# A change to a kernel

A Trainium2 kernel in raw Bass. Each change is traced through the code before it is run; then its result is given, and at the end why.

## The inputs

The reference program's inputs, by name, type and shape:

~~~text
x: float32 [32, 128, 128]
ctx_1024: float32 [32, 77, 128]
L0_attn_Wq: float32 [1024, 128]
L0_attn_Wk: float32 [1024, 128]
L0_attn_Wv: float32 [1024, 128]
L0_attn_Wg: float32 [8, 128]
L0_attn_bg: float32 [8]
L0_attn_Wdl: float32 [96, 128]
L0_attn_Lparam: float32 [8, 12]
L0_attn_Wo: float32 [128, 1024]
L0_attn_ln_g: float32 [128]
L0_attn_ln_b: float32 [128]
L0_xattn_Wq: float32 [128, 128]
L0_xattn_bq: float32 [128]
L0_xattn_Wk: float32 [128, 128]
L0_xattn_bk: float32 [128]
L0_xattn_Wv: float32 [128, 128]
L0_xattn_bv: float32 [128]
L0_xattn_Wo: float32 [128, 128]
L0_xattn_bo: float32 [128]
L0_ffn_norm_weight: float32 [128]
L0_ffn_gate_w: float32 [8, 128]
L0_ffn_w1: float32 [8, 256, 128]
L0_ffn_b1: float32 [8, 256]
L0_ffn_w2: float32 [8, 128, 256]
L0_ffn_b2: float32 [8, 128]
L1_attn_Wqkv: float32 [384, 128]
L1_attn_Wout: float32 [128, 128]
L1_attn_Wpos: float32 [16, 4]
L1_attn_coeffs: float32 [4, 101]
L1_xattn_ln_gamma: float32 [128]
L1_xattn_ln_beta: float32 [128]
L1_xattn_w_q: float32 [128, 1024]
L1_xattn_w_kv: float32 [128, 2048]
L1_xattn_w_out: float32 [1024, 128]
L1_xattn_b_out: float32 [128]
L1_xattn_gate: float32 [1]
L1_ffn_router_w: float32 [16, 128]
L1_ffn_gate_up_proj: float32 [16, 128, 256]
L1_ffn_down_proj: float32 [16, 128, 128]
L1_ffn_shared_gate_w: float32 [512, 128]
L1_ffn_shared_up_w: float32 [512, 128]
L1_ffn_shared_down_w: float32 [128, 512]
~~~

## The kernel

This version passes the check below. Parts that the changes do not touch are left out, as marked.

~~~python
from collections import namedtuple
from contextlib import ExitStack
import numpy as np
import concourse.bass as bass
from concourse import mybir
F32 = mybir.dt.float32
BF16 = mybir.dt.bfloat16
U32 = mybir.dt.uint32
I32 = mybir.dt.int32
ALU = mybir.AluOpType
ACT = mybir.ActivationFunctionType
AX = mybir.AxisListType
P = 128
BATCH = 32
T = 128
D = 128
M = 77
G = 4
GROUPS = BATCH // G
GT = G * T
# ... lines 21 to 34 left out
        self.engine, self.semaphore, self.i, self.per_group, self.links = engine, semaphore, i, per_group, 0
# ... lines 36 to 56 left out
        self.bank = ctx.enter_context(nc.psum_tensor("bank", [P, 8, 512], F32))
# ... lines 58 to 77 left out
    def __init__(self, core, sbuf, name, eps=LN_EPS):
        self.core, self.nc, self.eps = core, core.nc, eps
# ... lines 80 to 133 left out
        self.core, self.loads, self.landed, self.count = core, [], {}, {}
# ... lines 135 to 148 left out
TB = P // LEVELS
NB = T // TB
SMALL = H1 + LEVELS * H1
HALF = NB // 2 * H1 * TB
PAIR = G * H1
# ... lines 154 to 165 left out
def decay_constants():
# ... lines 167 to 170 left out
    spread = np.broadcast_to(of_head[:, None, :, None], (PAIR, NB // 2, H1, TB)).reshape(PAIR, HALF)
# ... lines 172 to 189 left out
def stage1(nc, core, w, a, scratch, bias_dram, waits, following):
    with ExitStack() as local:
# ... lines 192 to 217 left out
        sums = sbuf("s1_sums", [P, T])
        stationary = sbuf("s1_chosen_rows", [P, 2, G, T])
        moving = sbuf("s1_spread_rows", [P, 2, HALF])
        decay = sbuf("s1_decay", [P, 2, HALF])
        weight = sbuf("s1_weight", [P, 2, HALF])
        aT = sbuf("s1_aT", [P, 2, H1, T])
        sem = core.plain_semaphore
# ... lines 225 to 261 left out
        x_ready = sem("s1_x_ready")
        filled = sem("s1_filled")
        drained = sem("s1_drained")
        bank = core.bank
        LEVEL, SCORE, OUT = 2, 4, 6
        waits.update(x_of=lambda engine, g: engine.wait_ge(x_ready, g + 1),
# ... lines 268 to 277 left out
        def take(*user):
            place[user] = len(place)
# ... lines 280 to 285 left out
        for step in range(FIRST, LAST):
# ... lines 287 to 297 left out
            if group_at(step, SOFT) is not None:
                take("sums", group_at(step, SOFT))
# ... lines 300 to 361 left out
        def _(pool):
# ... lines 363 to 381 left out
            def operands_of(g):
                pool.wait_ge(drained, place["sums", g] + 1)
# ... lines 384 to 388 left out
                for half in range(2):
                    rows = slice(2 * half * PAIR, (2 * half + 1) * PAIR)
                    t = slice(half * (T // 2), (half + 1) * (T // 2))
                    shape = [PAIR, NB // 2, H1, TB]
                    nc.gpsimd.tensor_tensor(
                        moving[rows, g % 2, :].rearrange("p (a h b) -> p a h b", h=H1, b=TB),
                        sums[rows, t].rearrange("p (a b) -> p a b", b=TB).unsqueeze(2).to_broadcast(shape),
                        w.s1_minus_head[rows, :].unsqueeze(1).unsqueeze(3).to_broadcast(shape),
                        ALU.mult).then_inc(operands_ready, 1)
                    pool.wait_ge(operands_ready, 4 * g + half + 1)
                for half in range(2):
                    rows = slice((2 * half + 1) * PAIR, (2 * half + 2) * PAIR)
                    nc.gpsimd.tensor_tensor(
                        stationary[rows, g % 2, :, :], sums[rows, :].unsqueeze(1).to_broadcast([PAIR, G, T]),
                        w.s1_of_batch[rows, :].unsqueeze(2).to_broadcast([PAIR, G, T]),
                        ALU.mult).then_inc(operands_ready, 1)
                    pool.wait_ge(operands_ready, 4 * g + half + 3)
# ... lines 406 to 412 left out
            def add_to_x(g):
# ... lines 414 to 421 left out
                nc.gpsimd.tensor_tensor(x, x, z[:, :, :], ALU.add).then_inc(x_ready, 1)
# ... lines 423 to 427 left out
            nc.gpsimd.affine_select(out=core.ident[:, :], in_=core.ident[:, :], compare_op=ALU.not_equal, fill=1.0, base=0,
# ... lines 429 to 445 left out
        def _(act):
# ... lines 447 to 492 left out
            def keep_sums(g):
                act.wait_ge(filled, place["sums", g] + 1)
                if g:
                    act.wait_ge(operands_ready, 4 * g)
                nc.scalar.copy(sums[:, :], bank[:, ring_bank("sums", g), 0:T]).then_inc(drained, 1)
# ... lines 498 to 544 left out
        def _(dve):
# ... lines 546 to 581 left out
            def soft_of(g):
                dve.wait_ge(log_ready, g + 1)
                if g:
                    dve.wait_ge(filled, place["sums", g - 1] + 1)
# ... lines 586 to 627 left out
            def z_of(g):
                dve.wait_ge(rstd2_ready, g + 1)
                if g:
                    dve.wait_ge(x_ready, g)
# ... lines 632 to 662 left out
        def _(pe):
            def fill(*user):
                if place[user] >= len(RINGED):
                    pe.wait_ge(drained, place[user] - len(RINGED) + 1)
                return ring_bank(*user)
# ... lines 668 to 674 left out
            def flip_xn(g):
                into = fill("xnT", g)
# ... lines 677 to 683 left out
            def small_of(g):
                into = fill("small", g)
# ... lines 686 to 692 left out
            def sums_of(g):
                into = fill("sums", g)
                pe.wait_ge(rates_ready, g + 1)
                nc.tensor.matmul(bank[:, into, 0:T], rates[:, :, :].rearrange("p r c -> p (r c)"), w.upto[:, :], start=True, stop=True).then_inc(filled, 1)
            def query_of(b, c):
                into = fill("q", b, c)
# ... lines 699 to 703 left out
            def value_of(b, c):
                into = fill("v", b, c)
# ... lines 706 to 708 left out
            def logdecay_of(b):
                g, n = b // G, b % G
                pe.wait_ge(operands_ready, 4 * (g + 1))
                into = [fill("decay", b, j) for j in range(2)]
                for j in range(2):
                    rows = slice(2 * j * PAIR, 2 * (j + 1) * PAIR)
                    nc.tensor.matmul(bank[:, into[j], :], stationary[rows, g % 2, n, :], moving[rows, g % 2, :],
# ... lines 716 to 745 left out
            def filters():
                into = fill("filtered", 0)
# ... lines 748 to 750 left out
            def head_bias():
                into = fill("by_head", 0)
# ... lines 753 to 755 left out
            def flip_bias(k):
                into = fill("bias", k)
                pe.wait_ge(bias_landed, 32)
                half, first = k // 2, 4 * (k % 2)
                nc.tensor.matmul(bank[:, into, :], w.flip[:, :],
                                 reversed_bias[half][:, first:first + 4, :].rearrange("p h t -> p (h t)"), start=True,
# ... lines 762 to 798 left out
H = 16
# ... lines 800 to 805 left out
    def __init__(self, core, sbuf, name, keys, bias=None, shares=False):
        self.core, self.nc, self.keys, self.bias, self.shares = core, core.nc, keys, bias, shares
# ... lines 808 to 885 left out
LANE = P // LANES
# ... lines 887 to 901 left out
def narrow_attention(nc, core, w, s, t, before, stack, ctxT_dram=None, bias=None):
# ... lines 903 to 907 left out
    def folded(weight, first, columns):
        return weight[:, :, :].rearrange("p h d -> p (h d)")[:, first:first + columns]
# ... lines 910 to 928 left out
    sem = core.plain_semaphore
# ... lines 930 to 955 left out
    x_ready = sem(s + "_x_ready")
    bank = core.bank
# ... lines 958 to 961 left out
    def take(*user):
        place[user] = len(place)
# ... lines 964 to 1163 left out
    def by_vector(dve, piece, following=None):
# ... lines 1165 to 1216 left out
        def add_to_x(b):
# ... lines 1218 to 1221 left out
            nc.vector.tensor_tensor(x, bank[:, WORK, OUT], x, ALU.add).then_inc(x_ready, 1)
# ... lines 1223 to 1258 left out
    def by_tensor(pe, piece, following=None):
        def fill(*user):
            if place[user] >= len(FLIPS):
                pe.wait_ge(drained, place[user] - len(FLIPS) + 1)
            return flip_bank(*user)
        def fold_bias():
            into = fill("bias", 0)
            pe.wait_ge(bv_ready, 1)
            nc.tensor.matmul(bank[:, into, 0:D], bv_wide[:, :], t["o"][:, :], start=True, stop=True).then_inc(filled, 1)
        def flip_xn(g):
            into = fill("xn", g)
# ... lines 1270 to 1273 left out
        def project_k(g):
            into = fill("k", g)
# ... lines 1276 to 1281 left out
        def project_q(g):
            into = fill("q", g)
# ... lines 1284 to 1286 left out
        def project_v(g):
            into = fill("v", g)
# ... lines 1289 to 1292 left out
        def scores_of(b):
# ... lines 1294 to 1299 left out
            for r in range(LANES):
                rows = slice(LANE * r, LANE * (r + 1))
                last = nc.tensor.matmul(bank[:, SCORE + r, 0:LANES * keys],
                                        qT[rows, b % G * T:(b % G + 1) * T],
                                        own[rows, b % 2, :, :].rearrange("p j m -> p (j m)"), start=True,
                                        stop=True, tile_position=(LANE * r, 0))
            last.then_inc(scored, 1)
        def flip_p(b, part):
            pe.wait_ge(exp_ready, 2 * b + part + 1)
            for q in (2 * part, 2 * part + 1):
                into = fill("p", b, q)
# ... lines 1311 to 1314 left out
        def weigh(b):
            pe.wait_ge(drained, max(place["p", b, 3], place["v", b // G]) + 1)
            pe.wait_ge(ones_ready, 1)
            if b:
                pe.wait_ge(x_ready, b)
# ... lines 1320 to 1330 left out
        def output_of(b):
            pe.wait_ge(o_ready, b + 1)
            if b:
                pe.wait_ge(x_ready, b)
# ... lines 1335 to 1415 left out
    after = After(x_of=lambda engine, g: engine.wait_ge(x_ready, G * (g + 1)),
                  memory=lambda engine: engine.wait_ge(x_ready, BATCH), score_banks=None, work_bank=None,
# ... lines 1418 to 1440 left out
FLIGHTS = 4
# ... lines 1442 to 1454 left out
def stage3(nc, core, w, a, sorted_dram, done_dram, regions_cleared, before, stack):
# ... lines 1456 to 1482 left out
    sums = sbuf("sums", [P, E3])
    running = sbuf("running", [P, SORTED + 1, E3], BF16)
    earlier = sbuf("earlier", [P, P], BF16)
# ... lines 1486 to 1494 left out
    rows = tokens[:, 0:FLIGHTS, :, :].rearrange("p f n d -> p (f n) d")
# ... lines 1496 to 1498 left out
    def sem(name):
        return core.ctx.enter_context(nc.semaphore("s3_" + name))
# ... lines 1501 to 1528 left out
    gathered = [sem(f"gathered{k}") for k in range(2)]
# ... lines 1530 to 1533 left out
    x_ready = sem("x_ready")
    added = sem("added")
    bank = core.bank
# ... lines 1537 to 1540 left out
    def take(*user):
        turn[user] = len(turn)
# ... lines 1543 to 1551 left out
    take("rows", 0)
    take("rows", 1)
    for q in range(QUADS3):
        if q + 2 < QUADS3:
            take("rows", q + 2)
# ... lines 1557 to 1587 left out
    def by_sync(sp):
# ... lines 1589 to 1591 left out
        def load(q):
            for n in range(q * G, (q + 1) * G, 2):
                pair = nc.sync.value_load(pairs_index[0:1, n // 2:n // 2 + 1], min_val=0, max_val=ALL_ROWS ** 2 - 1)
                for k, tile in enumerate((pair & (ALL_ROWS - 1), pair >> ALL_ROWS.bit_length() - 1)):
                    sp.dma_start(rows[:, (n + k) % (FLIGHTS * G), :],
# ... lines 1597 to 1602 left out
        for q in range(QUADS3):
            if q + FLIGHTS < QUADS3:
                sp.wait_ge(filled, turn["rows", q] + 1)
# ... lines 1606 to 1611 left out
    def by_gpsimd(pool, piece, following=None):
# ... lines 1613 to 1641 left out
        def add_total(g):
# ... lines 1643 to 1645 left out
            nc.gpsimd.tensor_tensor(x, x, total[:, g % 2, :, :], ALU.add).then_inc(x_ready, 1)
# ... lines 1647 to 1677 left out
    def gather(pool, step):
# ... lines 1679 to 1688 left out
        for k in range(2):
            nc.gpsimd.indirect_dma_start(
                out=rows[:, j % 2 * 2 * G + 2 * n + k, :], out_offset=None, in_=done_dram[:, :],
                in_offset=bass.IndirectOffsetOnAxis(ap=done_index[:, b, k:k + 1], axis=0)).then_inc(gathered[j % 2], 16)
    def add_results(dve, g):
        j = g - DENSE
        dve.wait_ge(gathered[j % 2], (j // 2 + 1) * G * 2 * 16)
        dve.wait_ge(x_normed, GROUPS)
        for k in range(2):
            if k:
                dve.wait_ge(added, 2 * j + 1)
            for n in range(G):
                x = core.x[:, g * G + n, :]
                last = nc.vector.scalar_tensor_tensor(
                    out=x, in0=rows[:, j % 2 * 2 * G + 2 * n + k, :], scalar=share[:, g * G + n, k:k + 1], in1=x,
# ... lines 1704 to 1706 left out
    def by_scalar(act, piece, following=None):
# ... lines 1708 to 1749 left out
        def keep_offset(g):
            act.wait_ge(filled, turn["offset", g] + 1)
            if g >= 2:
                act.wait_ge(x_ready, g - 1)
# ... lines 1754 to 1768 left out
        def keep_rows(q):
            act.wait_ge(filled, turn["rows", q] + 1)
            if q >= 2:
                act.wait_ge(hidden_done, CHUNKS * UNITS3 + q - 1)
            nc.scalar.activation(rowsT[:, q % 2, :], bank[:, turn_bank("rows", q), :], ACT.Copy,
# ... lines 1774 to 1826 left out
    def by_vector(dve, piece, following=None):
# ... lines 1828 to 1839 left out
        def route(g):
# ... lines 1841 to 1860 left out
            if g >= DENSE:
# ... lines 1862 to 1864 left out
                link(nc.vector.tensor_reduce(sums[:, :], chosen[:, tens, :].rearrange("p n e -> p e n"), AX.X, ALU.add))
                if j == 0:
                    dve.wait_ge(constants_ready, 1)
                nc.vector.tensor_tensor(running[:, j + 1, :], running[:, j, :], sums[:, :],
# ... lines 1869 to 2000 left out
    def by_tensor(pe, piece, following=None):
        def fill(*user):
            if turn[user] >= 2:
                pe.wait_ge(drained, turn[user] - 1)
            return turn_bank(*user)
        def flip_tokens(g):
            into = fill("xnT", g)
# ... lines 2008 to 2011 left out
        def logits_of(g):
            into = fill("logits", g)
# ... lines 2014 to 2018 left out
        def flip_combine(g):
            into = fill("ahead or combine", g)
# ... lines 2021 to 2025 left out
        def count_ahead(g):
            into, j = fill("ahead or combine", g), g - DENSE
# ... lines 2028 to 2038 left out
        def count_all():
            into = fill("counts", 0)
# ... lines 2041 to 2043 left out
        def offset_of(g):
            into = fill("offset", g)
# ... lines 2046 to 2072 left out
        def flip_rows(q):
            into = fill("rows", q)
            pe.wait_ge(rows_landed[q % FLIGHTS], (q // FLIGHTS + 1) * G * 16)
            for n in range(G):
                last = nc.tensor.transpose(bank[:, into, n * T:(n + 1) * T], rows[:, (q * G + n) % (FLIGHTS * G), :],
# ... lines 2078 to 2082 left out
        def hidden_of_tiles(q, owned):
            pe.wait_ge(drained, turn["rows", q] + 1)
# ... lines 2085 to 2092 left out
        def flip_hidden(q):
            pe.wait_ge(gelu_ready, q + 1)
            for c in range(CHUNKS):
                into = fill("hidden", q, c)
# ... lines 2097 to 2196 left out
    def x_of(engine, g):
        if g < DENSE:
            engine.wait_ge(x_ready, g + 1)
# ... lines 2200 to 2202 left out
    after = After(x_of=x_of, memory=lambda engine: engine.wait_ge(core.set_back, 1),
                  score_banks=lambda pe: pe.wait_ge(biased, QUADS3),
                  work_bank=lambda pe: pe.wait_ge(out_used, LAST), gather=gather)
# ... lines 2206 to 2212 left out
    before = row[None, :] - np.arange(TAPS)[:, None]
# ... lines 2214 to 2227 left out
class Ring:
# ... lines 2229 to 2232 left out
    def take(self, *user):
        self.place[user] = len(self.place)
    def bank(self, *user):
        return RING + self.place[user] % RINGS
    def fill(self, pe, *user):
        if self.place[user] >= RINGS:
            pe.wait_ge(self.drained, self.place[user] - RINGS + 1)
        return self.bank(*user)
# ... lines 2241 to 2253 left out
def stage5(nc, core, w, ctxT_dram, route, x_from):
    with ExitStack() as local:
# ... lines 2256 to 2276 left out
        sem = core.plain_semaphore
# ... lines 2278 to 2301 left out
        x_ready = sem("s5_x_ready")
        bank = core.bank
        ring = route.ring
        take, ring_bank, place, filled, drained = ring.take, ring.bank, ring.place, ring.filled, ring.drained
# ... lines 2306 to 2438 left out
        def _(dve):
# ... lines 2440 to 2488 left out
            def add_to_x(b):
# ... lines 2490 to 2492 left out
                nc.vector.tensor_tensor(x, bank[:, OUT, 0:D], x, ALU.add).then_inc(x_ready, 1)
                if b % G == G - 1:
                    dve.wait_ge(x_ready, b + 1)
# ... lines 2496 to 2528 left out
        def _(pe):
# ... lines 2530 to 2532 left out
            def fold(k, left, right, folded):
                for pair in range(H // 4):
                    for e in range(2):
                        c, rows = H // 4 * k + pair, slice(DH5 * e, DH5 * (e + 1))
                        last = nc.tensor.matmul(fold_bank(2 * k + e)[:, pair, :], left[rows, c % PAIRS, :],
                                                right[rows, c % PAIRS, :], start=True, stop=True,
# ... lines 2539 to 2541 left out
            def flip_xn(g):
                into = ring.fill(pe, "xn", g)
# ... lines 2544 to 2547 left out
            def key_of(g, h):
                into = ring.fill(pe, "k", g, h)
# ... lines 2550 to 2554 left out
            def values_of(b, q):
                into, g = ring.fill(pe, "v", b, q), b // G
# ... lines 2557 to 2575 left out
            def flip_p(b, q):
                pe.wait_ge(share_ready, 2 * b + q // 2 + 1)
                into = ring.fill(pe, "p", b, q)
# ... lines 2579 to 2583 left out
            def weigh(b):
                pe.wait_ge(drained, max(place["p", b, QUAD - 1], place["v", b, QUAD - 1]) + 1)
                if b:
                    pe.wait_ge(x_ready, b)
                for j in range(TILES5):
                    last = nc.tensor.matmul(bank[:, OUT, 0:D], pT[:, b % 2, j, :],
                                            values(b, j // PER_QUAD)[:, j % PER_QUAD, :], start=(j == 0),
                                            stop=(j == TILES5 - 1))
                last.then_inc(weighed, 1)
            for k in range(2):
                fold(k, w.s5_wkT, w.s5_wqT, keys_folded)
            pe.wait_ge(wo_scaled, 1)
            for k in range(2, 4):
                fold(k, w.s5_wvT, w.s5_wo, values_folded)
            pe.wait_ge(kq_ready, FOLDS)
            for h in range(H):
                key_of(0, h)
            flip_xn(0)
            for step in range(BATCH + 2):
                if step < BATCH:
                    scores_of(step)
                if step >= 2:
                    weigh(step - 2)
                if 1 <= step <= BATCH:
                    for q in range(QUAD):
                        values_of(step - 1, q)
                for q in range(QUAD):
                    if 1 <= step <= BATCH:
                        flip_p(step - 1, q)
                    if heads_in(step):
                        key_of(step // G + 1, heads_in(step)[q])
                if step % G == G - 1 and step // G + 1 < GROUPS:
                    flip_xn(step // G + 1)
                route.by_tensor(pe, step)
        def x_to(engine):
            engine.wait_ge(x_ready, BATCH)
# ... lines 2620 to 2626 stand in the diff
def stage6_weights(w, a):
    w.s6_routerT = w.load("s6", "w_s6_routerT", [P, E6], a["s6_routerT"])
    w.s6_count = w.load("s6", "w_s6_count", [P, E6], a["count"].unsqueeze(0).to_broadcast([P, E6]))
    w.s6_gateup = w.load("s6", "w_s6_gateup", [P, E6, EXP6], a["s6_gateup"].rearrange("e d f -> d e f"))
    w.s6_down = w.load("s6", "w_s6_down", [P, E6, D], a["s6_down"].rearrange("e f d -> f e d"))
    w.s6_sgateT = w.load("s6", "w_s6_sgateT", [P, SHARED * P], a["s6_sgateT"])
    w.s6_supT = w.load("s6", "w_s6_supT", [P, SHARED * P], a["s6_supT"])
    w.s6_sdownT = w.load("s6", "w_s6_sdownT", [P, SHARED, D], a["s6_sdownT"].rearrange("(c p) d -> p c d", p=P))
    w.earlier = w.load("s6", "w_earlier", [P, P], a["earlier"])
    w.tile_start = w.load("s6", "w_tile_start", [1, TILES6], a["tile_start"].unsqueeze(0))
    w.owner_digit = w.load("s6", "w_owner_digit", [1, TILES6], a["owner_digit"].unsqueeze(0))
    w.row_digit = w.load("s6", "w_row_digit", [1, TILES6], a["row_digit"].unsqueeze(0))
class Routing:
    def __init__(self, core, w, stack, sorted_dram, regions_cleared):
        self.core, self.nc, self.w, self.sorted_dram = core, core.nc, w, sorted_dram
        self.regions_cleared = regions_cleared
        def sbuf(name, shape, dtype=F32):
            return stack.enter_context(core.nc.sbuf_tensor("s6_" + name, shape, dtype))
        def sem(name):
            return core.plain_semaphore("s6_" + name)
        self.ring = Ring(core)
        self.stats = sbuf("stats", [P, G, 6])
        self.moments = sbuf("moments", [P, 2, G, 2])
        self.variance = sbuf("variance", [P, G])
        self.rstd = sbuf("rstd", [P, 2, G])
        self.logits = sbuf("logits", [P, G, E6])
        self.best = sbuf("best", [P, 2, G, 8])
        self.where = sbuf("where", [P, G, 8], U32)
        self.index = sbuf("index", [P, BATCH])
        self.score = sbuf("score", [P, G])
        self.chosen = sbuf("chosen", [P, BATCH, E6], BF16)
        self.sums = sbuf("sums", [P, E6])
# ... lines 2659 to 2661 left out
        self.earlier = sbuf("earlier", [P, P], BF16)
        self.before = sbuf("before", [P, BATCH, E6])
# ... lines 2664 to 2711 left out
    def by_vector(self, dve, step):
        nc, w = self.nc, self.w
        for g, k in self.phases(step):
# ... lines 2715 to 2734 left out
            if k == 4:
# ... lines 2736 to 2754 left out
                nc.vector.tensor_reduce(self.sums[:, :], self.chosen[:, batches, :].rearrange("p n e -> p e n"), AX.X,
# ... lines 2756 to 2759 left out
                nc.vector.tensor_tensor(self.running[:, g + 1, :], self.running[:, g, :], self.sums[:, :],
# ... lines 2761 to 2807 left out
        nc, bank, ring = self.nc, self.core.bank, self.ring
# ... lines 2809 to 2828 left out
    def by_tensor(self, pe, step):
        nc, bank, ring = self.nc, self.core.bank, self.ring
        for g, k in self.phases(step):
            if k == 2:
                into = ring.fill(pe, "xnT", g)
# ... lines 2834 to 2838 left out
            if k == 3:
                into = ring.fill(pe, "logits", g)
# ... lines 2841 to 2845 left out
            if k == 5:
                into = ring.fill(pe, "before", g)
# ... lines 2848 to 2860 left out
def stage6(nc, core, w, route, out, sorted_dram, done_dram, x_from):
    with ExitStack() as local:
        def sbuf(name, shape, dtype=F32):
            return local.enter_context(nc.sbuf_tensor(name, shape, dtype))
        silu = sbuf("s6_silu", [P, 2, GT])
        shared = sbuf("s6_shared", [P, RECENT, GT])
        hidden = sbuf("s6_hidden", [P, 2, GT])
        hiddenT = sbuf("s6_hiddenT", [P, 2, GT])
        rowsT = sbuf("s6_rowsT", [P, 2, GT])
        routed = sbuf("s6_routed", [P, 2, G, D])
        rows = sbuf("s6_rows", [P, TILES6, D])
        padded = sbuf("s6_padded", [P, 2, E6], I32)
        ends = sbuf("s6_ends", [P, E6])
        starts = sbuf("s6_starts", [P, E6])
        gap = sbuf("s6_gap", [1, E6])
        place = sbuf("s6_place", [P, BATCH, E6])
        done = sbuf("s6_done", [P, BATCH])
        done_index = sbuf("s6_done_index", [P, BATCH], U32)
        passed = sbuf("s6_passed", [1, TILES6, E6 - 1])
        skipped = sbuf("s6_skipped", [1, TILES6, E6 - 1])
        owner = sbuf("s6_owner", [1, 2, TILES6])
        owners = sbuf("s6_owners", [1, 2, QUADS6, G])
        owners_index = sbuf("s6_owners_index", [1, QUADS6], I32)
        pairs = sbuf("s6_pairs", [1, 2, TILES6 // 2, 2])
        pairs_index = sbuf("s6_pairs_index", [1, TILES6 // 2], I32)
        sem = core.plain_semaphore
        gateup_done = sem("s6_gateup_done")
        silu_ready = sem("s6_silu_ready")
        hidden_ready = sem("s6_hidden_ready")
        down_done = sem("s6_down_done")
        x_ready = sem("s6_x_ready")
        settled = sem("s6_settled")
        owners_ready = sem("s6_owners_ready")
        first_rows_ready = sem("s6_first_rows_ready")
# ... lines 2895 to 2901 stand in the diff
        GATE, SUM = 0, 7
        LOADED = 6
# ... lines 2904 to 2911 stand in the diff
        def unit(chunk):
            return chunk if chunk < FIRST_SHARED else chunk + QUADS6
        def expert_unit(q):
            return FIRST_SHARED + q
        for step in range(BATCH + 2, LAST):
            route.take_turns(step)
        ring.take("total", 0)
        ring.take("rows", 0)
        ring.take("rows", 1)
        for q in range(QUADS6):
            if q + 2 < QUADS6:
                ring.take("rows", q + 2)
            if q:
# ... lines 2925 to 2930 stand in the diff
        block = core.block
        @block.sync
        def _(sp):
            x_from(sp)
            def load(q):
                for n in range(q * G, (q + 1) * G, 2):
                    pair = nc.sync.value_load(pairs_index[0:1, n // 2:n // 2 + 1], min_val=0, max_val=ALL_ROWS ** 2 - 1)
                    for k, tile in enumerate((pair & (ALL_ROWS - 1), pair >> ALL_ROWS.bit_length() - 1)):
                        sp.dma_start(rows[:, n + k, :], tiles_dram[bass.ds(tile & (ALL_ROWS - 1), 1), :, :].rearrange(
                            "k p d -> p (k d)")).then_inc(rows_landed[q], 16)
            sp.wait_ge(first_rows_ready, 1)
            for k in range(2):
                sp.wait_ge(route.dispatched[k], GROUPS // 2 * G * 16)
            for q in range(LOADED):
                load(q)
            for q in range(QUADS6):
                sp.wait_ge(ring.drained, ring.place["routed", q] + 1)
                sp.dma_start(done_dram[q * GT:(q + 1) * GT, :].rearrange("(n p) d -> p n d", p=P),
# ... lines 2949 to 2959 stand in the diff
            for step in range(BATCH + 2, LAST):
                route.by_gpsimd(pool, step)
            pool.wait_ge(done_ready, 1)
# ... lines 2963 to 2974 stand in the diff
            def silu_of(u):
                act.wait_ge(gateup_done, u + 1)
                if u >= 2:
                    act.wait_ge(hidden_ready, u - 1)
                nc.scalar.activation(silu[:, u % 2, :], bank[:, GATE + 2 * (u % 2), :],
                                     ACT.Silu).then_inc(silu_ready, 1)
            def keep_rows(q):
                act.wait_ge(ring.filled, ring.place["rows", q] + 1)
                if q >= 2:
                    act.wait_ge(gateup_done, expert_unit(q - 2) + 1)
                nc.scalar.copy(rowsT[:, q % 2, :], bank[:, ring.bank("rows", q), :]).then_inc(ring.drained, 1)
            def expert_silu(q):
                u = expert_unit(q)
                act.wait_ge(gateup_done, u + 1)
                if u >= 2:
                    act.wait_ge(hidden_ready, u - 1)
                nc.scalar.activation(silu[:, u % 2, :].rearrange("p (n f) -> p n f", f=P), gate_and_up(u)[:, :, 0:P],
                                     ACT.Silu).then_inc(silu_ready, 1)
            def keep_hidden(q):
                act.wait_ge(ring.filled, ring.place["hidden", q] + 1)
                if q >= 2:
                    act.wait_ge(ring.filled, ring.place["routed", q - 2] + 1)
                nc.scalar.copy(hiddenT[:, q % 2, :], bank[:, ring.bank("hidden", q), :]).then_inc(ring.drained, 1)
            def keep_routed(q):
                act.wait_ge(ring.filled, ring.place["routed", q] + 1)
                if q >= 2:
                    act.wait_ge(routed_stored[q % 2], 16 * (q // 2))
                nc.scalar.copy(routed[:, q % 2, :, :].rearrange("p n d -> p (n d)"),
                               bank[:, ring.bank("routed", q), :]).then_inc(ring.drained, 1)
            nc.scalar.preload_act_table_set("silu_and_others")
            for step in range(BATCH + 2, LAST):
                for s in units_in(step):
                    silu_of(unit(s))
                route.by_scalar(act, step)
            keep_rows(0)
            keep_rows(1)
            expert_silu(0)
            for q in range(QUADS6):
                if q + 1 < QUADS6:
                    expert_silu(q + 1)
                if q + 2 < QUADS6:
                    keep_rows(q + 2)
# ... lines 3017 to 3024 stand in the diff
            x_from(dve)
            def shared_of(s):
                dve.wait_ge(silu_ready, unit(s) + 1)
                if s >= RECENT:
                    dve.wait_ge(down_done, (s - RECENT) // SHARED + 1)
                nc.vector.tensor_tensor(shared[:, s % RECENT, :], bank[:, GATE + 2 * (unit(s) % 2) + 1, :],
                                        silu[:, unit(s) % 2, :], ALU.mult).then_inc(hidden_ready, 1)
            def add_shared(i):
                dve.wait_ge(down_done, i + 1)
                x = core.x[:, i * G:(i + 1) * G, :]
                nc.vector.tensor_tensor(x, bank[:, SUM, :].rearrange("p (n d) -> p n d", d=D), x,
# ... lines 3036 to 3042 stand in the diff
                nc.vector.tensor_scalar(padded[:, 0, :], bank[:, ring.bank("total", 0), 0:E6], float(P - 1), None,
                                        ALU.add).then_inc(ring.drained, 1)
                dve.wait_ge(ring.drained, ring.place["total", 0] + 1)
                nc.vector.tensor_scalar(padded[:, 1, :], padded[:, 0, :], 7, 7, ALU.logical_shift_right,
                                        ALU.logical_shift_left).then_inc(settled, 1)
                dve.wait_ge(settled, 1)
                nc.vector.tensor_tensor_scan(ends[:, :], padded[:, 1, :], route.no_rows[:, :], 0.0, ALU.add,
                                             ALU.add)
                nc.vector.tensor_scalar(gap[:, :], padded[0:1, 1, :], -1.0, float(REGION), ALU.mult,
                                        ALU.add).then_inc(settled, 1)
                dve.wait_ge(settled, 2)
                tile_start = w.tile_start[:, :].unsqueeze(2).to_broadcast([1, TILES6, E6 - 1])
                nc.vector.tensor_tensor(passed[:, :, :],
                                        ends[0:1, 0:E6 - 1].unsqueeze(1).to_broadcast([1, TILES6, E6 - 1]), tile_start,
                                        ALU.is_le).then_inc(settled, 1)
                dve.wait_ge(settled, 3)
                nc.vector.tensor_tensor(skipped[:, :, :], passed[:, :, :],
                                        gap[:, 0:E6 - 1].unsqueeze(1).to_broadcast([1, TILES6, E6 - 1]),
                                        ALU.mult).then_inc(settled, 1)
                dve.wait_ge(settled, 4)
                nc.vector.tensor_reduce(owner[:, 1, :], skipped[:, :, :], AX.X, ALU.add).then_inc(settled, 1)
                dve.wait_ge(settled, 5)
                nc.vector.tensor_tensor(owner[:, 1, :], owner[:, 1, :], w.tile_start[:, :],
                                        ALU.add).then_inc(settled, 1)
                dve.wait_ge(settled, 6)
                nc.vector.tensor_scalar(owner[:, 1, :], owner[:, 1, :], float(E6 * REGION - P), None,
                                        ALU.min).then_inc(settled, 1)
                dve.wait_ge(settled, 7)
                nc.vector.tensor_tensor(pairs[:, 0, :, :].rearrange("p k n -> p (k n)"), owner[:, 1, :],
                                        w.row_digit[:, :], ALU.mult).then_inc(settled, 1)
                dve.wait_ge(settled, 8)
                nc.vector.tensor_tensor(pairs[:, 1, :, 0], pairs[:, 0, :, 0], pairs[:, 0, :, 1],
                                        ALU.add).then_inc(settled, 1)
                dve.wait_ge(settled, 9)
                nc.vector.tensor_copy(pairs_index[:, :], pairs[:, 1, :, 0]).then_inc(first_rows_ready, 1)
                nc.vector.tensor_reduce(owner[:, 0, :], passed[:, :, :], AX.X, ALU.add).then_inc(settled, 1)
                dve.wait_ge(settled, 10)
                nc.vector.tensor_tensor(owners[:, 0, :, :].rearrange("p k n -> p (k n)"), owner[:, 0, :],
                                        w.owner_digit[:, :], ALU.mult).then_inc(settled, 1)
                dve.wait_ge(settled, 11)
                nc.vector.tensor_reduce(owners[:, 1, :, 0], owners[:, 0, :, :], AX.X, ALU.add).then_inc(settled, 1)
                dve.wait_ge(settled, 12)
                nc.vector.tensor_copy(owners_index[:, :], owners[:, 1, :, 0]).then_inc(owners_ready, 1)
            def done_places():
                nc.vector.tensor_tensor(starts[:, :], ends[:, :], padded[:, 1, :], ALU.subtract).then_inc(settled, 1)
                dve.wait_ge(settled, 13)
                nc.vector.tensor_tensor(place[:, :, :], route.chosen[:, :, :],
                                        starts[:, :].unsqueeze(1).to_broadcast([P, BATCH, E6]),
                                        ALU.mult).then_inc(settled, 1)
                dve.wait_ge(settled, 14)
                nc.vector.tensor_reduce(done[:, :], place[:, :, :], AX.X, ALU.add).then_inc(settled, 1)
                dve.wait_ge(settled, 15)
                nc.vector.tensor_tensor(done[:, :], done[:, :], route.rank[:, :], ALU.add).then_inc(settled, 1)
                dve.wait_ge(settled, 16)
                nc.vector.tensor_copy(done_index[:, :], done[:, :]).then_inc(done_ready, 1)
            def expert_hidden(q):
                u = expert_unit(q)
                dve.wait_ge(silu_ready, u + 1)
                if q >= 2:
                    dve.wait_ge(ring.filled, ring.place["hidden", q - 2] + 1)
                by_tile = "p (n f) -> p n f"
# ... lines 3104 to 3113 stand in the diff
                    settle()
                for s in units_in(step):
                    shared_turn(s)
            done_places()
            for q in range(QUADS6):
                expert_hidden(q)
            for s in range(FIRST_SHARED, GROUPS * SHARED):
                shared_turn(s)
# ... lines 3122 to 3130 stand in the diff
            def total():
                into = ring.fill(pe, "total", 0)
                nc.tensor.matmul(bank[:, into, 0:E6], route.ones[:, :], route.running[:, GROUPS, :], start=True,
                                 stop=True).then_inc(ring.filled, 1)
            def shared_hidden(s):
                i, c, u = s // SHARED, s % SHARED, unit(s)
                pe.wait_ge(ring.drained, ring.place["xnT", i] + 1)
                if u >= 2:
                    pe.wait_ge(hidden_ready, u - 1)
                gate = GATE + 2 * (u % 2)
                nc.tensor.matmul(bank[:, gate, :], w.s6_sgateT[:, c * P:(c + 1) * P], route.xnT(i), start=True,
                                 stop=True)
                nc.tensor.matmul(bank[:, gate + 1, :], w.s6_supT[:, c * P:(c + 1) * P], route.xnT(i), start=True,
                                 stop=True).then_inc(gateup_done, 1)
            def shared_down(i):
                pe.wait_ge(hidden_ready, unit(SHARED * i + SHARED - 1) + 1)
                if i:
                    pe.wait_ge(x_ready, i)
                for n in range(G):
                    for c in range(SHARED):
                        last = nc.tensor.matmul(bank[:, SUM, n * D:(n + 1) * D],
# ... lines 3152 to 3160 stand in the diff
                pe.wait_ge(rows_landed[q], G * 16)
                for n in range(G):
                    last = nc.tensor.transpose(bank[:, into, n * T:(n + 1) * T], rows[:, q * G + n, :],
                                               core.ident[:, :])
                last.then_inc(ring.filled, 1)
            def owners_of(q):
                digits = nc.tensor.value_load(owners_index[0:1, q:q + 1], min_val=0, max_val=E6 ** G - 1)
                return [(digits >> 4 * n) & (E6 - 1) for n in range(G)]
            def expert_gateup(q, owners):
                u = expert_unit(q)
                pe.wait_ge(ring.drained, ring.place["rows", q] + 1)
                if u >= 2:
                    pe.wait_ge(hidden_ready, u - 1)
                for n in range(G):
                    last = nc.tensor.matmul(gate_and_up(u)[:, n, :], rowsT[:, q % 2, n * T:(n + 1) * T],
                                            w.s6_gateup[:, bass.ds(owners[n], 1), :], start=True, stop=True)
                last.then_inc(gateup_done, 1)
            def expert_flip(q):
                into = ring.fill(pe, "hidden", q)
                pe.wait_ge(hidden_ready, expert_unit(q) + 1)
                for n in range(G):
                    last = nc.tensor.transpose(bank[:, into, n * T:(n + 1) * T],
                                               hidden[:, q % 2, n * P:(n + 1) * P], core.ident[:, :])
                last.then_inc(ring.filled, 1)
            def expert_down(q, owners):
                into = ring.fill(pe, "routed", q)
                pe.wait_ge(ring.drained, ring.place["hidden", q] + 1)
                for n in range(G):
                    last = nc.tensor.matmul(bank[:, into, n * D:(n + 1) * D], hiddenT[:, q % 2, n * T:(n + 1) * T],
                                            w.s6_down[:, bass.ds(owners[n], 1), :], start=True, stop=True)
                last.then_inc(ring.filled, 1)
            for step in range(BATCH + 2, LAST):
                for s in units_in(step):
                    shared_chunk(s)
                route.by_tensor(pe, step)
                if step == BATCH + 7:
                    total()
            pe.wait_ge(owners_ready, 1)
            expert_rows(0)
            expert_rows(1)
            now = owners_of(0)
            expert_gateup(0, now)
            for q in range(QUADS6):
                if q + 1 < QUADS6:
                    later = owners_of(q + 1)
                    expert_gateup(q + 1, later)
                if q + 2 < QUADS6:
                    expert_rows(q + 2)
                if q:
# ... lines 3210 to 3219 stand in the diff
    out = {"x": f["x"], "band": band, "upto": upto, "own": own}
    out["s1_stationary"], out["s1_moving"], out["s1_of_batch"], out["s1_minus_head"] = decay_constants()
    out["s1_wq"], out["s1_wk"], out["s1_wv"] = f["L0_attn_Wq"], f["L0_attn_Wk"], f["L0_attn_Wv"]
    out["s1_woT"] = f["L0_attn_Wo"].T
    levels = f["L0_attn_Wdl"].reshape(H1, -1, D)[:, :LEVELS].transpose(1, 0, 2).reshape(LEVELS * H1, D)
    out["s1_small"] = np.concatenate([f["L0_attn_Wg"], levels]).T
    out["s1_bias"] = np.concatenate([f["L0_attn_bg"], f["L0_attn_Lparam"][:, :LEVELS].T.reshape(-1)])
    out["s1_g"], out["s1_b"] = f["L0_attn_ln_g"], f["L0_attn_ln_b"]
    out["flip"] = np.eye(P, dtype=np.float32)[::-1]
    out["ctxT"] = f["ctx_1024"].reshape(BATCH * M, D).T
    out["lane_of"] = narrow_constants()
    for name in ("q", "k", "v", "o"):
        out[f"s2_w{name}T"] = f[f"L0_xattn_W{name}"].T
        out[f"s2_b{name}"] = f[f"L0_xattn_b{name}"]
    out["s3_norm"], out["s3_gateT"] = f["L0_ffn_norm_weight"], f["L0_ffn_gate_w"].T
    out["s3_w1T"] = f["L0_ffn_w1"].reshape(E3 * HID, D).T
    out["s3_b1T"] = f["L0_ffn_b1"].reshape(E3 * CHUNKS, P).T
    out["s3_w2T"] = f["L0_ffn_w2"].transpose(0, 2, 1).reshape(E3 * HID, D)
    out["s3_b2"], out["s3_b1"] = f["L0_ffn_b2"], f["L0_ffn_b1"].reshape(-1)
    out["count"] = np.arange(16, dtype=np.float32)
    out["earlier"] = np.triu(np.ones((P, P), np.float32), 1)
    out["tile_start"] = P * np.arange(TILES6, dtype=np.float32)
    out["owner_digit"] = (float(E6) ** (np.arange(TILES6) % G)).astype(np.float32)
    out["row_digit"] = (float(E6 * REGION // P) ** (np.arange(TILES6) % 2) / P).astype(np.float32)
    for k, name in enumerate(("q", "k", "v")):
        out[f"s4_w{name}T"] = f["L1_attn_Wqkv"][k * D:(k + 1) * D].T
    out["s4_woT"] = f["L1_attn_Wout"].T
    out["ramp"], out["s4_coeffsT"], out["s4_wposT"] = ramp_constants(), f["L1_attn_coeffs"].T, f["L1_attn_Wpos"].T
    out["s5_gamma"], out["s5_beta"] = f["L1_xattn_ln_gamma"], f["L1_xattn_ln_beta"]
    out["s5_wqT"], out["s5_wo"] = f["L1_xattn_w_q"].T, f["L1_xattn_w_out"]
# ... lines 3250 to 3253 left out
    out["s6_supT"], out["s6_sdownT"] = f["L1_ffn_shared_up_w"].T, f["L1_ffn_shared_down_w"].T
# ... lines 3255 to 3261 left out
        core = Core(nc, ctx)
# ... lines 3263 to 3306 left out
~~~

## The check

Each version is built for the chip and then run in the instruction-level simulator with its race detector on. The run must end, and the outputs must be finite and agree with the reference within bounds. A version can fail by a data race, a semaphore race, a deadlock, NaN or inf, wrong values, a read of memory that it has not written, or a refusal by the build. The simulator fills memory that was never written with NaN and refuses most reads of bytes that still belong to an earlier tile.

## Change 1, to the kernel above

~~~diff
--- before.py
+++ after.py
@@ -2620,7 +2620,7 @@
         return x_to
 SHARED = 4
 EXP6 = 2 * P
-RECENT = 6
+RECENT = 2 * SHARED
 QUADS6 = TILES6 // G
 PHASES = 11
 LAG = G + 2
@@ -2895,7 +2895,7 @@
         done_ready = sem("s6_done_ready")
         rows_landed = [sem(f"s6_rows_landed{q}") for q in range(QUADS6)]
         routed_stored = [sem(f"s6_routed_stored{k}") for k in range(2)]
-        gathered = sem("s6_gathered")
+        gathered = [sem(f"s6_gathered{k}") for k in range(2)]
         summed = sem("s6_summed")
         out_landed = sem("s6_out_landed")
         bank, ring = core.bank, route.ring
@@ -2904,8 +2904,9 @@
         ALL_ROWS = E6 * REGION // P
         tiles_dram = sorted_dram.rearrange("(k p) d -> k p d", p=P)
         LAST = (GROUPS - 1) * G + LAG + PHASES
-        UNITS = {BATCH + 3: 3, BATCH + 5: 1, BATCH + 7: 1, BATCH + 8: 7}
+        UNITS = {BATCH + 3: 2, BATCH + 5: 2, BATCH + 7: 2, BATCH + 8: 6}
         FIRST_SHARED = sum(UNITS.values())
+        LAST_CHUNKS = (GROUPS - 1) * SHARED
         def units_in(step):
             first = sum(n for s, n in UNITS.items() if s < step)
             return range(first, first + UNITS.get(step, 0))
@@ -2925,6 +2926,10 @@
                 ring.take("routed", q - 1)
             ring.take("hidden", q)
         ring.take("routed", QUADS6 - 1)
+        ring.take("last sum", 0)
+        HALF = G // 2
+        def by_tokens(columns):
+            return columns.rearrange("p (n d) -> p n d", d=D)
         def gate_and_up(u):
             pair = GATE + 2 * (u % 2)
             return bank[:, pair:pair + 2, :].rearrange("p k (n f) -> p (k n) f", f=EXP6)
@@ -2949,11 +2954,16 @@
                              routed[:, q % 2, :, :]).then_inc(routed_stored[q % 2], 16)
                 if q + LOADED < QUADS6:
                     load(q + LOADED)
-            for i in range(GROUPS):
+            for i in range(GROUPS - 1):
                 sp.wait_ge(summed, i + 1)
                 sp.dma_start(out.rearrange("n t d -> t n d")[:, i * G:(i + 1) * G, :],
                              core.x[:, i * G:(i + 1) * G, :]).then_inc(out_landed, 16)
-            sp.wait_ge(out_landed, GROUPS * 16)
+            for k in range(2):
+                n = (GROUPS - 1) * G + k * HALF
+                sp.wait_ge(summed, GROUPS + k)
+                sp.dma_start(out.rearrange("n t d -> t n d")[:, n:n + HALF, :],
+                             core.x[:, n:n + HALF, :]).then_inc(out_landed, 16)
+            sp.wait_ge(out_landed, (GROUPS + 1) * 16)
         @block.gpsimd
         def _(pool):
             x_from(pool)
@@ -2963,12 +2973,13 @@
             for k in range(2):
                 pool.wait_ge(routed_stored[k], QUADS6 // 2 * 16)
             for n in range(BATCH):
-                if n and n % G == 0:
-                    pool.wait_ge(gathered, n * 16)
+                i = n // G
+                if n % G == 0 and i >= 2:
+                    pool.wait_ge(gathered[i % 2], i // 2 * G * 16)
                 nc.gpsimd.indirect_dma_start(
                     out=rows[:, n, :], out_offset=None, in_=done_dram[:, :],
                     in_offset=bass.IndirectOffsetOnAxis(ap=done_index[:, n:n + 1], axis=0)
-                    ).then_inc(gathered, 16)
+                    ).then_inc(gathered[i % 2], 16)
         @block.scalar
         def _(act):
             x_from(act)
@@ -3017,8 +3028,10 @@
                 if q:
                     keep_routed(q - 1)
                 keep_hidden(q)
+                if q >= QUADS6 - 2:
+                    silu_of(unit(FIRST_SHARED + q - (QUADS6 - 2)))
             keep_routed(QUADS6 - 1)
-            for s in range(FIRST_SHARED, GROUPS * SHARED):
+            for s in range(FIRST_SHARED + 2, GROUPS * SHARED):
                 silu_of(unit(s))
         @block.vector
         def _(dve):
@@ -3036,7 +3049,7 @@
                                         ALU.add).then_inc(x_ready, 1)
             def shared_turn(s):
                 shared_of(s)
-                if s % SHARED == 2 and s >= SHARED:
+                if s % SHARED == 2 and SHARED <= s < LAST_CHUNKS:
                     add_shared(s // SHARED - 1)
             def settle():
                 dve.wait_ge(ring.filled, ring.place["total", 0] + 1)
@@ -3104,10 +3117,22 @@
                 nc.vector.tensor_tensor(hidden[:, q % 2, :].rearrange(by_tile, f=P), gate_and_up(u)[:, :, P:EXP6],
                                         silu[:, u % 2, :].rearrange(by_tile, f=P), ALU.mult).then_inc(hidden_ready, 1)
             def add_routed(i):
-                dve.wait_ge(gathered, (i + 1) * G * 16)
+                dve.wait_ge(gathered[i % 2], (i // 2 + 1) * G * 16)
                 dve.wait_ge(x_ready, i + 1)
                 x = core.x[:, i * G:(i + 1) * G, :]
                 nc.vector.tensor_tensor(x, x, rows[:, i * G:(i + 1) * G, :], ALU.add).then_inc(summed, 1)
+            def add_last_group():
+                i = GROUPS - 1
+                dve.wait_ge(gathered[i % 2], (i // 2 + 1) * G * 16)
+                x = core.x[:, i * G:(i + 1) * G, :]
+                nc.vector.tensor_tensor(x, x, rows[:, i * G:(i + 1) * G, :], ALU.add).then_inc(x_ready, 1)
+                dve.wait_ge(x_ready, GROUPS)
+                sums = by_tokens(bank[:, ring.bank("last sum", 0), :])
+                for k in range(2):
+                    dve.wait_ge(down_done, GROUPS + k)
+                    half = core.x[:, i * G + k * HALF:i * G + (k + 1) * HALF, :]
+                    nc.vector.tensor_tensor(half, sums[:, k * HALF:(k + 1) * HALF, :], half,
+                                            ALU.add).then_inc(summed, 1)
             for step in range(BATCH + 2, LAST):
                 route.by_vector(dve, step)
                 if step == BATCH + 8:
@@ -3122,9 +3147,9 @@
                 if s % SHARED == 3 and s // SHARED >= 5:
                     add_routed(2 * (s // SHARED) - 10)
                     add_routed(2 * (s // SHARED) - 9)
+            add_shared(GROUPS - 2)
             add_routed(GROUPS - 2)
-            add_shared(GROUPS - 1)
-            add_routed(GROUPS - 1)
+            add_last_group()
         @block.tensor
         def _(pe):
             x_from(pe)
@@ -3152,9 +3177,20 @@
                                                 shared[:, (SHARED * i + c) % RECENT, n * T:(n + 1) * T],
                                                 w.s6_sdownT[:, c, :], start=(c == 0), stop=(c == SHARED - 1))
                 last.then_inc(down_done, 1)
+            def last_down():
+                i = GROUPS - 1
+                into = ring.fill(pe, "last sum", 0)
+                pe.wait_ge(hidden_ready, unit(SHARED * i + SHARED - 1) + 1)
+                for n in range(G):
+                    for c in range(SHARED):
+                        last = nc.tensor.matmul(bank[:, into, n * D:(n + 1) * D],
+                                                shared[:, (SHARED * i + c) % RECENT, n * T:(n + 1) * T],
+                                                w.s6_sdownT[:, c, :], start=(c == 0), stop=(c == SHARED - 1))
+                    if n % HALF == HALF - 1:
+                        last.then_inc(down_done, 1)
             def shared_chunk(s):
                 shared_hidden(s)
-                if s % SHARED == 1 and s >= SHARED:
+                if s % SHARED == 1 and SHARED <= s < LAST_CHUNKS:
                     shared_down(s // SHARED - 1)
             def expert_rows(q):
                 into = ring.fill(pe, "rows", q)
@@ -3210,10 +3246,14 @@
                     expert_down(q - 1, before)
                 expert_flip(q)
                 before, now = now, later
+                if q >= QUADS6 - 2:
+                    shared_hidden(FIRST_SHARED + q - (QUADS6 - 2))
             expert_down(QUADS6 - 1, before)
-            for s in range(FIRST_SHARED, GROUPS * SHARED):
+            shared_down(FIRST_SHARED // SHARED - 1)
+            for s in range(FIRST_SHARED + 2, GROUPS * SHARED):
                 shared_chunk(s)
-            shared_down(GROUPS - 1)
+            shared_down(GROUPS - 2)
+            last_down()
 def laid_out(inputs):
     f = {k: np.asarray(v) for k, v in inputs.items()}
     band, upto, own = level_constants()
~~~

### Trace

1. Hunks in order.
- `RECENT` 6 → 8: `s6_shared` grows by 4 KiB per partition.
- `gathered` becomes two semaphores.
- `UNITS` 2, 2, 2, 6 (`FIRST_SHARED` stays 12); `LAST_CHUNKS` = 28.
- New ring user `("last sum", 0)`; `HALF` = 2; `by_tokens`.
- Sync: seven group stores, two half stores on `summed` 8 and 9; `out_landed` to 144.
- Pool: gathers count on `gathered[i % 2]`.
- Scalar: `silu_of` of chunks 12, 13 moves into the expert loop.
- Vector: `add_shared` stops at s < 28; `add_routed` waits per parity; new `add_last_group`; new tail order.
- Tensor: new `last_down` into the ring bank; `shared_down` stops at s < 28; `shared_hidden` 12, 13 move; new tail.

2. Unit counts. With Q = `QUADS6`, `unit(s)` = s below 12, s + Q above, and `expert_unit(q)` = 12 + q. `gateup_done`, `silu_ready` and `hidden_ready` must rise in unit order. In tensor iteration q = Q−2, `expert_gateup(Q-1)` is unit 11+Q, the last expert unit. `shared_hidden(12)` follows it as unit 12+Q, and `shared_hidden(13)` at q = Q−1 is unit 13+Q. Scalar issues `expert_silu(Q-1)` before `silu_of(unit(12))` in the same iteration. Vector still runs all `expert_hidden` and then `shared_turn(12)`. The three counts stay in unit order.

3. Can the moved chunks deadlock? `shared_hidden(12)` waits `hidden_ready ≥ 11+Q`, met by `expert_hidden(Q-2)`, which `expert_flip(Q-2)` has just awaited. `shared_hidden(13)` waits 12+Q, from `expert_hidden(Q-1)`, awaited by `expert_flip(Q-1)`. These waits also free the gate pair `u % 2` from both readers, since `expert_hidden` waits `silu_ready` first. Scalar's `silu_of(12+Q)` needs `gateup_done ≥ 13+Q`, which tensor gives right after `expert_flip(Q-2)` with no later scalar step in between. `expert_down(Q-1)` needs `keep_hidden(Q-1)`, which scalar issues before `silu_of(13+Q)`. No cycle forms.

4. `down_done` and `x_ready`. Chunks 5 and 9 issue `shared_down` 0 and 1. `shared_down(2)`, once at chunk 13, is now explicit after `expert_down(Q-1)`. It waits `hidden_ready ≥ 12` and `x_ready ≥ 2` (`add_shared(1)` at s = 10). Chunks 17, 21, 25 issue groups 3, 4, 5, the tail issues 6 (count 7), and `last_down` gives 8 and 9. Vector's `add_shared` runs at s = 6, 10, …, 26 for groups 0–5, then group 6 in the tail, so `x_ready` = 7. The first add of `add_last_group` makes 8, matching `wait_ge(x_ready, GROUPS)`.

5. Slots of `shared`, s % 8. `shared_of(s)` waits `down_done ≥ (s-8)//4 + 1`. At s = 12 this is 2, group 1, the reader of chunk 4 in slot 4. At s = 16 it is 3, given before chunk 14. At s = 28–31 it is 6, group 5, reader of chunks 20–23 in slots 4–7. Group 6 sits in slots 0–3, so delaying `shared_down(6)` to the tail overwrites nothing. The space total cannot be formed from the printed lines.

6. The new `UNITS`. Chunks per step: 0–1, 2–3, 4–5, 6–11. `total()` follows step `BATCH + 7` on tensor, after chunks 4–5, and those need `hidden_ready ≥ 4` from vector steps +3 and +5. `settle()` runs at step +8 after vector's chunks 4–5. Chunk s needs `("xnT", s // 4)` drained. Group 1 is first needed at +7 and group 2 at +8, as before. The `route` phases are left out.

7. Gathers. Group i raises `gathered[i % 2]` by 64. Pool waits before group 2 for `gathered[0] ≥ 64`, before group 3 for `gathered[1] ≥ 64`, and before group 7 for `gathered[1] ≥ 192`. Each semaphore therefore carries one group in flight. Can `add_routed(i)` be met by the wrong DMAs? Its value (i//2+1)·64 is every gather of that parity through group i, and group i+2 is issued only after that same value. `add_last_group` waits 256 on `gathered[1]`, the full total. The `rows` slots 0–31 are overwritten only after the `routed_stored` waits, which follow every `expert_rows` transpose.

8. `summed` and the stores. `add_routed` 0, 1 run at s = 23, then 2, 3 at s = 27, then 4, 5 at s = 31. Group 5 needs `x_ready ≥ 6`, given at s = 26. `add_routed(6)` follows `add_shared(6)` and waits `x_ready ≥ 7`. `summed` is 7 there, and the halves give 8 and 9. Sync waits `GROUPS + k` = 8, 9 for batches 28–29 and 30–31. Nine stores give 144 = (8+1)·16.

9. Entry to the new bank. `ring.fill(pe, "last sum", 0)` waits for `drained` of the bank's previous user, a `hidden` or `routed` turn drained by scalar. The bank is not `SUM`, so `add_shared(6)` reading bank 7 does not meet it. `last_down` waits `hidden_ready ≥ 32+Q`, the last `shared_of`. Columns 0–511 are all written, each group opening with `start=(c == 0)`. A later start clears only bits of finished groups, so values survive.

10. Reads of the new bank. `last_down` issues n = 0, 1 into columns 0–255 of `bank[:, into]`, and the last matmul of n = 1 raises `down_done` to 8. It then issues n = 2, 3, eight more matmuls, into columns 256–511 of the same bank on all 128 partitions, with no wait between. In `add_last_group`, k = 0 waits `down_done ≥ 8` only and reads `sums[:, 0:2, :]`, columns 0–255 of that bank. What orders this read against the matmuls of n = 2, 3? The read raises `summed`, and tensor has no wait on `summed`. The wait for 9 comes only at k = 1, after the read. The earlier waits of `add_last_group` (`gathered[1] ≥ 256`, `x_ready ≥ 8`) depend on pool and vector, not on the second half of `last_down`. They may delay the read but do not order it. The Trainium skill, page "PSUM — Partial Sum Buffer", states that a TensorE write and a VectorE read in one bank and quadrant collide even at disjoint columns, and that guarding must be by bank and not by address. The columns are disjoint, the bank and all four quadrants are shared, and no line closes the pair.

11. Rest of `add_last_group`. Each add has one PSUM input and one SBUF input, which is legal for vector. The halves read x after `x_ready ≥ 8`, and the k = 1 read waits 9, after the last matmul. The store of batches 28–29 and the add on batches 30–31 touch different bytes.

12. Weighing. The unit counts, `shared` slots, `gathered`, `summed` and `out_landed` all close, and no cycle was found. One fault remains: the first-half read of the "last sum" bank is unordered against eight matmuls writing its other half, and the missing order holds on every schedule. Values stay right if only bytes are compared, so a check by address would let it through. A lesser risk is the 4 KiB growth of `s6_shared`, whose total could not be formed. The forecast is a PSUM bank conflict reported as a data race.

Verdict before the run: it fails with a data race (chance of passing: 22 in 100).

### Result

The version failed with a data race.

~~~text
PsumBankConflict: PSUM bank conflict (core 0): DVE READ(bank) and the earlier PE WRITE(bank) both use PSUM bank 4, partitions 0-31, and nothing orders them: the earlier instruction is PE instruction #8362 and engine DVE is only synchronized with PE instructions through #8354.
Prior Instruction I-26511 :  PE Matmult out=[dt.float32@bank_set+2432:[[4096, 128], [1, 128]]] in=[dt.float32@w_s6_sdownT_set+384:[[512, 128], [1, 128]], dt.float32@s6_shared_set+3968:[[4096, 128], [1, 128]]] start_tensor_calc=False stop_tensor_calc=True tile_size=(128, 128) tile_position=(0, 0)  update:S[s6_down_done]++1
Current Instruction I-25068 : DVE TensorTensor wait:S[s6_down_done]>=8 out=[dt.float32@x_all_set+3584:[[4096, 128], [1, 256]]] in=[dt.float32@bank_set+2048:[[4096, 128], [1, 256]], dt.float32@x_all_set+3584:[[4096, 128], [1, 256]]] op=AluOpType.add  update:S[s6_summed]++1
~~~

## Trying a fix

Step 10 found this. PE #8362 at `bank_set+2432` is the last matmul of n = 3, columns 384 to 511 of bank 4; the DVE read at `+2048` waits `down_done` ≥ 8, which covers PE only through #8354, eight matmuls earlier. The repair gives each half its own ring bank, so the early first-half read and store remain.

~~~diff
--- before.py
+++ after.py
@@ -2927,5 +2927,6 @@
             ring.take("hidden", q)
         ring.take("routed", QUADS6 - 1)
-        ring.take("last sum", 0)
+        for k in range(2):
+            ring.take("last sum", k)
         HALF = G // 2
         def by_tokens(columns):
@@ -3128,6 +3129,6 @@
                 nc.vector.tensor_tensor(x, x, rows[:, i * G:(i + 1) * G, :], ALU.add).then_inc(x_ready, 1)
                 dve.wait_ge(x_ready, GROUPS)
-                sums = by_tokens(bank[:, ring.bank("last sum", 0), :])
                 for k in range(2):
+                    sums = by_tokens(bank[:, ring.bank("last sum", k), :])
                     dve.wait_ge(down_done, GROUPS + k)
                     half = core.x[:, i * G + k * HALF:i * G + (k + 1) * HALF, :]
@@ -3180,9 +3181,9 @@
             def last_down():
                 i = GROUPS - 1
-                into = ring.fill(pe, "last sum", 0)
+                into = [ring.fill(pe, "last sum", k) for k in range(2)]
                 pe.wait_ge(hidden_ready, unit(SHARED * i + SHARED - 1) + 1)
                 for n in range(G):
                     for c in range(SHARED):
-                        last = nc.tensor.matmul(bank[:, into, n * D:(n + 1) * D],
+                        last = nc.tensor.matmul(bank[:, into[n // HALF], n * D:(n + 1) * D],
                                                 shared[:, (SHARED * i + c) % RECENT, n * T:(n + 1) * T],
                                                 w.s6_sdownT[:, c, :], start=(c == 0), stop=(c == SHARED - 1))
~~~

The matmuls of n = 2 and 3 now write another bank than the k = 0 read uses, and the k = 1 read waits for 9. The second `fill` asks for one more `drained` count. With N turns before "last sum", it needs N + 2 − `RINGS`, which all N drains meet if `RINGS` is at least 2; that value is not printed, though likely 3. No memory is added. A race hidden behind the first is the remaining risk, and looks small. Chance of passing: 88 in 100.

The patched version passed the check.

The run confirms that with two banks the reported conflict is gone and no other fault shows; it was not run on a chip. This cures the fault and keeps the early first-half read and store. It gives up a second ring bank, and both `fill` waits now stand before the first half's matmuls. "likely 3" for `RINGS` was a guess at left-out lines; the run does not show the value. No other printed place needs mending.

## Why change 1 failed

The deciding rule is in the Trainium skill, page "PSUM — Partial Sum Buffer": two engines that access one bank and quadrant at the same time collide even at disjoint columns, so accesses are to be ordered by bank and quadrant, not by address.

The original `shared_down` raised `down_done` once, after its last matmul, and the next `shared_down` waited for the `x_ready` that `add_shared` raises, so `add_shared` never read a bank still being written.

On a chip, an overlap raises `PSUM_COLLISION` and can return wrong data (not run).

The trace in hindsight. Step 10 decided it and holds. One sentence of step 11 is false as written: only the two half adds have a PSUM input, while the first add of `add_last_group` reads `x` and `rows`, both in SBUF; this did not touch the verdict. Step 9 rested on left-out `RING` and `RINGS` for "The bank is not `SUM`" and for the previous user being "a `hidden` or `routed` turn". The message settles the first, bank 4 against 7, and the printed `ring.take` order supports the second, since the seven turns before `("last sum", 0)` are all `hidden` or `routed`. Step 6 rested on the left-out `route` phases; the patched version, which keeps the new `UNITS`, passed. The space doubt of steps 5 and 12 is settled: the 4 KiB growth of `s6_shared` built and ran.

To carry over. When a change splits one matmul result into parts signalled early, check whether the first part's reader shares a PSUM bank and quadrant with matmuls still to be issued. Disjoint columns do not separate them. Either the read is ordered against each of those matmuls, before it or after it, or the parts go to separate banks or quadrants.
